# A change to a kernel

A Trainium2 kernel in raw Bass. Each change is traced through the code before it is run; then its result is given, and at the end why.

## The inputs

From the reference program:

~~~python
kernel_name = 'mk_gnn_resnorm_d1_gnn_r8_ec00a8'
~~~

The reference program's inputs, by name, type and shape:

~~~text
x: float32 [6250, 128]
src: int32 [200000]
dst: int32 [200000]
edge_attr_128: float32 [200000, 128]
L0_gnn_Wq: float32 [8, 128, 16]
L0_gnn_Wk: float32 [8, 128, 16]
L0_gnn_Wv: float32 [8, 128, 16]
L0_gnn_Wke: float32 [8, 128, 16]
L0_gnn_Wve: float32 [8, 128, 16]
L0_gnn_gq: float32 [8, 16]
L0_gnn_bq: float32 [8, 16]
L0_gnn_gk: float32 [8, 16]
L0_gnn_bk: float32 [8, 16]
L0_gnn_gv: float32 [8, 16]
L0_gnn_bv: float32 [8, 16]
L0_gnn_gke: float32 [8, 16]
L0_gnn_bke: float32 [8, 16]
L0_gnn_gve: float32 [8, 16]
L0_gnn_bve: float32 [8, 16]
L0_gnn_relk_W: float32 [32, 16]
L0_gnn_relk_b: float32 [16]
L0_gnn_relk_g: float32 [16]
L0_gnn_relk_beta: float32 [16]
L0_gnn_relv_W: float32 [32, 16]
L0_gnn_relv_b: float32 [16]
L0_gnn_relv_g: float32 [16]
L0_gnn_relv_beta: float32 [16]
L0_gnn_z_W: float32 [16, 16]
L0_gnn_z_b: float32 [16]
L0_gnn_z_g: float32 [16]
L0_gnn_z_beta: float32 [16]
~~~

## The kernel

This version passes the check below. Parts that the changes do not touch are left out, as marked.

~~~python
import numpy as np
import concourse.bass as bass
from concourse import mybir
from contextlib import ExitStack
P = 128
N, E, F, H, D = 6250, 200000, 128, 8, 16
C = D - 1
HC = H * C
TILES = 4
GE = TILES * P
GROUPS = -(-E // GE)
KT = -(-E // (P * P))
# ... lines 13 to 16 left out
BLOCKS = -(-N // P)
# ... lines 18 to 20 left out
AW = 2 * F
# ... lines 22 to 31 left out
BATCH = 3
# ... lines 33 to 36 left out
FB = 4
ONES = 0x3F803F80
UNROLL = 12
PEEL = 24
STORE_LAG = 12
def edge_attention(nc, a, out):
    f32, bf16, i32, u32 = mybir.dt.float32, mybir.dt.bfloat16, mybir.dt.int32, mybir.dt.uint32
    ctx = ExitStack()
    with ctx:
        def sb(name, shape, dt=f32):
            return ctx.enter_context(nc.sbuf_tensor(name, shape, dt))
# ... lines 48 to 60 left out
        banks = ctx.enter_context(nc.psum_tensor("banks", [P, 8, 512], f32))
        bank = [banks[:, i, :] for i in range(8)]
        ident = sb("ident", [P, P])
        eps_c = sb("eps_c", [P, 1])
# ... lines 65 to 91 left out
        sems = edges(nc, a, dict(sems=sems, table=table, q_rank=q_rank, sums_d=sums_d, qk_d=qk_d, feat_d=feat_d, banks=banks, ident=ident,
                          w_edge=w_edge, cols=cols, rank_i=rank_i, nfeat=nfeat, feat=feat, eps_c=eps_c))
        mid.close()
        tail(nc, a, dict(sems=sems, qk_d=qk_d, fresh_d=fresh_d, lse_d=lse_d, sums_d=sums_d, chain_d=chain_d, banks=banks, bank=bank, ident=ident,
# ... lines 96 to 100 left out
    def sb(self, name, shape, dt=mybir.dt.float32):
        return self.scope.enter_context(self.nc.sbuf_tensor(name, shape, dt))
# ... lines 103 to 109 left out
def start(nc, a, t):
    f32, bf16, i32, u32 = mybir.dt.float32, mybir.dt.bfloat16, mybir.dt.int32, mybir.dt.uint32
    ALU, ACT, AX = mybir.AluOpType, mybir.ActivationFunctionType, mybir.AxisListType
    banks, bank, ident, table = t["banks"], t["bank"], t["ident"], t["table"]
    ph = Phase(nc)
    sb, sem = ph.sb, ph.sem
# ... lines 116 to 278 left out
    with nc.allow_non_contiguous_dma(reason="small weight and index layouts"), nc.Block(no_gpsimd_drain=True) as block:
        @block.sync
        def _(sp):
# ... lines 282 to 290 left out
            sp.dma_start(flat(src_i[0:LOW]), parts(a["src"], 0, LOW)).then_inc(s_src, 16)
            sp.wait_ge(s_lead, 2)
            sp.dma_start(flat(src_i[LOW:KF_P]), parts(a["src"], LOW, KF_P)).then_inc(s_src, 16)
            sp.dma_start(flat(src_i[KF_P:KF_P + 1])[:, 0:rest], a["src"][whole:E].rearrange("(o e) -> o e", o=1)).then_inc(s_src, 16)
# ... lines 295 to 313 left out
            for c in range(NP + 3):
# ... lines 315 to 342 left out
                if c == ZEROS_AT:
                    sp.wait_ge(s_pool2, MASKS + 4)
                    sp.dma_start(t["q_rank"][N:N + P, :], zero_q[:]).then_inc(s_st, 16)
                    sp.dma_start(t["sums_d"][ZERO_ROW:SUM_ROWS, :].rearrange("(k p) c -> p k c", p=P), zero_s[:].unsqueeze(1).to_broadcast([P, 1 + KT, AW])).then_inc(s_st, 16)
# ... lines 347 to 358 left out
        def _(pool):
# ... lines 360 to 367 left out
            g.memset(ident[:], 0.0).then_inc(s_pool, 1)
# ... lines 369 to 383 left out
            g.memset(t["eps_c"][:], EPS).then_inc(s_pool, 1)
# ... lines 385 to 442 left out
        def _(dve):
# ... lines 444 to 465 left out
            v.tensor_tensor(out=w_c[:].rearrange("p i (h d) -> p (i h) d", d=D),
                            in0=w_all[:].rearrange("p i (h d) -> p (i h) d", d=D),
                            in1=w_mean[:].unsqueeze(2).to_broadcast([P, 5 * H, D]), op=ALU.subtract).then_inc(s_wc, 1)
# ... lines 469 to 550 left out
            v.tensor_tensor(out=zbd[:], in0=mask[:], in1=small[:, 4:4 + D].unsqueeze(1).to_broadcast([P, H, D]), op=ALU.mult).then_inc(s_mat, 1)
# ... lines 552 to 560 left out
            v.tensor_copy(out=t["beta_row"][:].rearrange("o (h d) -> o h d", d=D), in_=t["rows16"][0:1, 2, :].unsqueeze(1).to_broadcast([1, H, D])).then_inc(s_nrow, 1)
            v.tensor_copy(out=t["zb_row"][:].rearrange("o (h d) -> o h d", d=D), in_=t["rows16"][0:1, 0, :].unsqueeze(1).to_broadcast([1, H, D])).then_inc(s_nrow, 1)
            def count(k):
# ... lines 564 to 568 left out
                link(v.tensor_tensor(out=cmp4[:, 0:nb, :], in0=hits[:, bs, 0:P], in1=n_f[:, bs].unsqueeze(2).to_broadcast([P, nb, P]), op=ALU.is_lt))
                link(v.tensor_copy(out=w_of[:, bs], in_=hits[:, bs, P]))
                v.tensor_reduce(out=cnt[:, bs], in_=cmp4[:, 0:nb, :], axis=AX.X, op=ALU.add).then_inc(s_cnt, 1)
# ... lines 572 to 621 left out
            for c in range(NP + 6):
# ... lines 623 to 638 left out
                if pair(n):
                    b, nb, rows = pair(n)
                    dve.wait_ge(s_qs, n + 1)
                    v.tensor_tensor(out=q[0:rows, n % 3, 0:nb, :], in0=q[0:rows, n % 3, 0:nb, :],
                                    in1=t["q_bias"][0:rows].unsqueeze(1).to_broadcast([rows, nb, F]), op=ALU.add).then_inc(s_q, 1)
                    dve.wait_ge(s_u, n + 1)
                    v.tensor_tensor(out=tb[0:rows, n % 3, 0:nb, :], in0=tb[0:rows, n % 3, 0:nb, :],
                                    in1=t["table_bias"][0:rows].unsqueeze(1).to_broadcast([rows, nb, 2 * HC]), op=ALU.add).then_inc(s_tb, 1)
                n = c - 2
                if pair(n):
# ... lines 649 to 653 left out
                    v.tensor_tensor(out=tb[0:rows, n % 3, 0:nb, :].rearrange("p b (h c) -> p b h c", c=C),
                                    in0=second[n % 2][0:rows, 0:nb * 2 * HC].rearrange("p (b h c) -> p b h c", b=nb, c=C),
                                    in1=rstd[0:rows, n % 2, 0:nb, H:3 * H].unsqueeze(3).to_broadcast([rows, nb, 2 * H, C]), op=ALU.mult).then_inc(s_u, 1)
# ... lines 657 to 659 left out
                    v.tensor_tensor(out=q[0:rows, n % 3, 0:nb, :].rearrange("p b (h d) -> p b h d", d=D),
                                    in0=first[n % 2][0:rows, 0:nb, 3 * HC:3 * HC + F].rearrange("p b (h d) -> p b h d", d=D),
                                    in1=rstd[0:rows, n % 2, 0:nb, 0:H].unsqueeze(3).to_broadcast([rows, nb, H, D]), op=ALU.mult).then_inc(s_qs, 1)
                n = c - 1
                if pair(n):
# ... lines 665 to 668 left out
                    v.tensor_reduce(out=var[0:rows, 0:nb, :], in_=sq[0:rows, 0:nb, :].rearrange("p b (h c) -> p b h c", c=C),
                                    axis=AX.X, op=ALU.add).then_inc(s_var, 1)
# ... lines 671 to 684 left out
        def _(act):
# ... lines 686 to 702 left out
            sc_.activation(dst_x[:, :, 0:P], dst_i[:], ACT.Copy).then_inc(s_dstx, 1)
            act.wait_ge(s_src, 16 * 3)
            sc_.activation(src_f, src_i[:], ACT.Copy).then_inc(s_srcf, 1)
            act.wait_ge(s_wt, 1)
            sc_.activation(w_ct[:, 0:4, :].rearrange("p i n -> p (i n)"), bank[0], ACT.Copy).then_inc(s_wtc, 1)
            sc_.activation(w_ct[:, 4, :], bank[1][:, 0:F], ACT.Copy).then_inc(s_wtc, 1)
            act.wait_ge(s_rank, 1)
            sc_.activation(feat[:, 0, :, :], rank[:], ACT.Copy).then_inc(s_f0, 1)
            act.wait_ge(s_srct, 1)
            by_part = t["cols"][:].rearrange("e (p k) -> e k p", k=KT)
            for i in range(4):
                n = min(4, KT - 4 * i)
                sc_.activation(by_part[:, 4 * i:4 * i + n, :], src_ps[i].rearrange("e (k p) -> e k p", p=P), ACT.Copy).then_inc(s_srcc, 1)
            act.wait_ge(s_prod, 1)
            sc_.activation(t["ends_f"][:], e16_ps, ACT.Copy).then_inc(s_wev, 1)
            by_head = lambda ap: ap.rearrange("p (h k c) -> p h k c", h=H, k=2)
            halves = lambda ap: ap.rearrange("p (k h c) -> p h k c", h=H, k=2)
            sc_.activation(t["w_node"][:, 0:HC], bank[5][:, 0:HC], ACT.Copy).then_inc(s_wev, 1)
            sc_.activation(by_head(t["w_node"][:, HC:3 * HC]), halves(bank[5][:, HC:3 * HC]), ACT.Copy).then_inc(s_wev, 1)
            sc_.activation(t["w_node"][:, 3 * HC:3 * HC + F], bank[5][:, 3 * HC:3 * HC + F], ACT.Copy).then_inc(s_wev, 1)
            sc_.activation(by_head(t["w_node"][:, 3 * HC + F:NW]), halves(bank[6][:, 0:2 * HC]), ACT.Copy).then_inc(s_wev, 1)
            sc_.activation(by_head(t["table_bias"][:]), halves(bank[6][:, 2 * HC:4 * HC]), ACT.Copy).then_inc(s_wev, 1)
            sc_.activation(t["q_bias"][:], bank[2][:, P:2 * P], ACT.Copy).then_inc(s_wev, 1)
            sc_.activation(t["zfold"][:], bank[2][:, 2 * P:3 * P], ACT.Copy).then_inc(s_wev, 1)
            sc_.activation(by_head(t["w_edge"][:, 0:2 * HC]), halves(bank[7][:, 0:2 * HC]), ACT.Copy).then_inc(s_wev, 1)
            sc_.activation(by_head(t["w_edge"][:, 2 * HC:4 * HC]), halves(bank[7][:, 2 * HC:4 * HC]), ACT.Copy).then_inc(s_wev, 1)
            for c in range(NP + 5):
                n = c - 2
                if pair(n):
# ... lines 732 to 735 left out
                    sc_.activation(lnv[0:rows, 0:nb, :], var[0:rows, 0:nb, :], ACT.Ln, bias=t["eps_c"][0:rows, 0:1], scale=1.0 / D).then_inc(s_ln, 1)
# ... lines 737 to 740 left out
                    sc_.activation(rstd[0:rows, n % 2, 0:nb, :], lnv[0:rows, 0:nb, :], ACT.Exp, scale=-0.5).then_inc(s_r, 1)
# ... lines 742 to 749 left out
                if pair(n):
# ... lines 751 to 754 left out
                    sc_.activation(xt[:, n % 2, 0:nb, 0:rows], x_ps[:, 0:nb * F].rearrange("p (c n) -> p c n", c=nb)[:, :, 0:rows], ACT.Copy).then_inc(s_xc, 1)
                n = c - 4
                if pair(n):
                    b, nb, rows = pair(n)
                    act.wait_ge(s_r1, n + 1)
                    sc_.activation(qp[0:rows, b:b + nb, F:2 * F], q1[0:rows, n % 2, 0:nb, :], ACT.Copy).then_inc(s_2, 1)
                n = c - 3
                if pair(n):
# ... lines 763 to 766 left out
                    sc_.activation(qp[0:rows, b:b + nb, 0:F], q[0:rows, n % 3, 0:nb, :], ACT.Copy).then_inc(s_1, 1)
                if c == FEAT_AT:
                    act.wait_ge(s_sqr, 1)
                    sc_.activation(feat[:, 1, :, :], sq_rank, ACT.Copy).then_inc(s_f1, 1)
        @block.tensor
        def _(pe):
# ... lines 773 to 781 left out
            for i in range(5):
                at = bank[0][:, i * F:(i + 1) * F] if i < 4 else bank[1][:, 0:F]
                last = nc.tensor.transpose(at, w_c[:, i, :], ident[:])
            last.then_inc(s_wt, 1)
            pe.wait_ge(s_srcf, 1)
            for k in range(KT):
                if k == KT - 1:
                    pe.wait_ge(s_wtc, 2)
                last = nc.tensor.transpose(src_ps[k // 4][:, (k % 4) * P:(k % 4 + 1) * P], src_f[:, k, :], ident[:])
# ... lines 791 to 800 left out
            nc.tensor.transpose(locT_ps[:, 0:P], loc[:, 0, KT - 1:KT], ident[:])
            nc.tensor.transpose(locT_ps[:, P:2 * P], loc[:, 1, KT - 1:KT], ident[:]).then_inc(s_locT, 1)
            pe.wait_ge(s_relt, 1)
            pe.wait_ge(s_sm, 16 * SMALLS)
            nc.tensor.transpose(col_ps, col_in[:], ident[0:10, 0:10]).then_inc(s_colT, 1)
# ... lines 806 to 837 left out
            for c in range(NP + 1):
# ... lines 839 to 851 left out
                if pair(n):
# ... lines 853 to 856 left out
                    for c2 in range(nb):
                        last = nc.tensor.transpose(x_ps[:, c2 * F:c2 * F + rows], xb[0:rows, n % XR, c2, :], ident[0:rows, 0:rows])
# ... lines 859 to 862 left out
                    nc.tensor.matmul(lbn_ps, identx[:, 2:P + 2], lb[:, 0:BLOCKS], start=True, stop=False)
                    nc.tensor.matmul(lbn_ps, corner[:], lb[0:1, 1:BLOCKS + 1], start=False, stop=True).then_inc(s_lbn, 1)
                    pe.wait_ge(s_here, 1)
                    nc.tensor.matmul(pre_ps[:, 0:BLOCKS], tri[:], here[:], start=True, stop=True)
                    nc.tensor.matmul(pre_ps[:, BLOCKS:2 * BLOCKS], ones[:], here[:], start=True, stop=True).then_inc(s_pre, 1)
    ph.close([])
    return ph.sems
def edges(nc, a, t):
    f32, bf16, i32, u32 = mybir.dt.float32, mybir.dt.bfloat16, mybir.dt.int32, mybir.dt.uint32
    ALU, ACT, AX = mybir.AluOpType, mybir.ActivationFunctionType, mybir.AxisListType
# ... lines 873 to 879 stand in the diff
    feat = t["feat"]
    gcol = sb("e_gcol", [P, FB, BATCH * TILES], i32)
    ysq = sb("e_ysq", [P, 2, TILES, 2 * HC])
    yvar = sb("e_yvar", [P, 2, TILES, 2 * H])
    yln = sb("e_yln", [P, TILES, 2 * H])
    yr = sb("e_yr", [P, 2, TILES, 2 * H])
# ... lines 886 to 895 stand in the diff
    oh = sb("e_oh", [P, OR, TILES, P])
    agg = sb("e_agg", [P, AG, TILES, AW])
    qkt = sb("e_qkt", [P, 2, P])
    y_ps, u_ps = banks[:, 0:2, 0:4 * HC], banks[:, 2:4, 0:4 * HC]
    eat_ps, qx_ps, agg_ps, misc = banks[:, 4, :], banks[:, 5, :], banks[:, 6, :], banks[:, 7, :]
    s_ea = [sem(f"ea_loaded{i}") for i in range(EA)]
    s_ft = [sem(f"features_cols_loaded{i}") for i in range(FB)]
    s_q = [sem(f"q_loaded{i}") for i in range(QR)]
    s_ga = [sem(f"gathered{i}") for i in range(RR)]
    s_sst = [sem(f"sums_stored{i}") for i in range(AG)]
    s_qst = [sem(f"qk_stored{i}") for i in range(2)]
    s_tr, s_eat = sem("ea_transposed"), sem("eat_copied")
    s_y, s_ysq, s_yv, s_yl, s_yr = sem("y_projected"), sem("y_squared"), sem("y_summed"), sem("y_ln"), sem("y_rstd")
    s_u, s_p, s_pt, s_psq = sem("u_projected"), sem("p_scaled"), sem("rows_added"), sem("p_squared")
    s_ohtp, s_oht, s_ohp, s_oh = sem("oht_coded"), sem("oht_ready"), sem("oh_coded"), sem("oh_ready")
    s_qx, s_pq, s_z, s_zl, s_zr = sem("q_expanded"), sem("pq_ready"), sem("z_summed"), sem("z_ln"), sem("z_rstd")
    s_qk0, s_qk, s_w2, s_h, s_zw = sem("qk_dot"), sem("qk_ready"), sem("w2_ready"), sem("h_ready"), sem("z_weight")
    s_agg, s_ags = sem("summed_to_ranks"), sem("sums_copied")
    s_qkt, s_qktc, s_init = sem("qk_transposed"), sem("qkt_copied"), sem("edges_init")
    INIT = 2
    def every(eng, body, last):
        for c in range(PEEL):
            body(c, 0, False)
        turns = (GROUPS - 1 - PEEL) // UNROLL
        with eng.Fori(0, turns) as i:
            for u in range(UNROLL):
                body(PEEL + u, i, True)
        for c in range(PEEL + UNROLL * turns, last):
            body(c, 0, False)
    def use(x, i, ring):
        return (UNROLL // ring) * i + (x // ring + 1)
    def batch(x, i):
        return (UNROLL // BATCH) * i + x // BATCH
    def is_group(x, loop):
        return loop or 0 <= x < GROUPS
    nc.clear_and_free_semaphores(t["sems"])
    def is_batch_end(x, loop):
        return is_group(x, loop) and (x % BATCH == BATCH - 1 or (not loop and x == GROUPS - 1))
    def groups_in(x, loop):
        return BATCH if loop or x % BATCH == BATCH - 1 else x % BATCH + 1
    with nc.Block(no_gpsimd_drain=True) as block:
        @block.sync
        def _(sp):
            r_used = sp.alloc_register("sp_used")
            r_w = [sp.alloc_register(f"sp_first_rank{j}") for j in range(TILES)]
            def body(c, i, loop):
                if is_group(c, loop):
                    n, k = UNROLL * i + c, c % EA
                    if loop or c >= EA:
                        sp.wait_ge(s_tr, n - EA + 1)
                    if loop or c < GROUPS - 1:
# ... lines 947 to 953 left out
                    if c % BATCH == 0:
                        b, kb = batch(c, i), (c // BATCH) % FB
                        if loop or c >= BATCH * FB:
                            used = c - BATCH * (FB - 1)
                            if loop:
                                sp.reg_alu(r_used, n, BATCH * (FB - 1), ALU.subtract)
# ... lines 960 to 962 left out
                        sp.dma_start(feat[0:3, kb, :], t["feat_d"][:, bass.ds(BE * b, BE)]).then_inc(s_ft[kb], 16)
                        sp.dma_start(gcol[:, kb, :], t["cols"][:, bass.ds(BATCH * TILES * b, BATCH * TILES)]).then_inc(s_ft[kb], 16)
                x = c - 1
                if is_group(x, loop):
                    n, k = UNROLL * i + x, x % QR
                    sp.reg_load(r_w, t["rank_i"][0:1, bass.ds(TILES * n, TILES)])
                    first = [sp.snap(r_w[j], min_val=0, max_val=N) for j in range(TILES)]
                    if loop or x >= QR:
                        sp.wait_ge(s_qx, n - QR + 1)
# ... lines 972 to 974 left out
                if is_group(x, loop):
                    n, k = UNROLL * i + x, x % AG
# ... lines 977 to 979 left out
                if is_batch_end(x, loop):
                    b, kb, ng = batch(x, i), (x // BATCH) % 2, groups_in(x, loop)
                    sp.wait_ge(s_qktc, b + 1)
                    sp.dma_start(t["qk_d"][:, bass.ds(BE * b, GE * ng)].rearrange("h (t e) -> t h e", e=P), qkt[0:H * TILES * ng, kb, :]).then_inc(s_qst[kb], 16)
            every(sp, body, GROUPS + STORE_LAG)
            for k in range(AG):
                sp.wait_ge(s_sst[k], 16 * len(range(k, GROUPS, AG)))
            for k in range(2):
                sp.wait_ge(s_qst[k], 16 * len(range(k, BATCHES, 2)))
        @block.tensor
        def _(pe):
            def sums(x, i, loop, half):
                if is_group(x, loop):
                    n = UNROLL * i + x
                    if half == 0:
                        pe.wait_ge(s_h, n + 1)
                        pe.wait_ge(s_qk, n + 1)
                        pe.wait_ge(s_oh, n + 1)
                    if half or loop or x >= 1:
                        pe.wait_ge(s_ags, 2 * n + half)
                    for j in (2 * half, 2 * half + 1):
                        last = nc.tensor.matmul(agg_ps[:, (j % 2) * AW:(j % 2 + 1) * AW], oh[:, x % OR, j, :],
                                                hh[:, x % HR, j, :, :, :].rearrange("p h s d -> p (h s d)"), start=True, stop=True)
                    last.then_inc(s_agg, 1)
            def project(x, i, at, out_ps, s_out):
                for j in range(TILES):
                    last = nc.tensor.matmul(out_ps[:, j // 2, (j % 2) * 2 * HC:(j % 2 + 1) * 2 * HC], eat[:, x % 4, j * P:(j + 1) * P],
                                            t["w_edge"][:, at:at + 2 * HC], start=True, stop=True)
                last.then_inc(s_out, 1)
            def body(c, i, loop):
                x = c - 4
                if is_group(x, loop):
                    n, kb = UNROLL * i + x, (x // BATCH) % FB
                    pe.wait_ge(s_ft[kb], 32 * (i + (x // BATCH) // FB + 1))
                    if loop or x >= 2:
# ... lines 1015 to 1032 stand in the diff
                    pe.wait_ge(s_eat, n + 1)
# ... lines 1034 to 1045 stand in the diff
                    last.then_inc(s_ohp, 1)
                    pe.wait_ge(s_q[k], 64 * use(x, i, QR))
                    if loop or x >= 1:
                        pe.wait_ge(s_pq, n)
                    for j in range(TILES):
                        for part in range(3):
# ... lines 1052 to 1075 stand in the diff
                if is_group(x, loop):
                    n, k = UNROLL * i + x, x % AG
                    act.wait_ge(s_agg, 2 * n + half + 1)
                    if half == 0 and (loop or x >= AG):
                        act.wait_ge(s_sst[k], 16 * (use(x, i, AG) - 1))
                    nc.scalar.activation(agg[:, k, 2 * half:2 * half + 2, :].rearrange("p j c -> p (j c)"), agg_ps, ACT.Copy).then_inc(s_ags, 1)
            def body(c, i, loop):
                x = c - 4
                if is_group(x, loop):
                    n = UNROLL * i + x
                    act.wait_ge(s_ohtp, n + 1)
                    if loop or x >= 2:
                        act.wait_ge(s_qx, n - 1)
                    nc.scalar.activation(oht[:, x % 2, :], misc, ACT.Relu).then_inc(s_oht, 1)
                if is_group(c, loop):
                    n = UNROLL * i + c
                    act.wait_ge(s_tr, n + 1)
# ... lines 1093 to 1099 stand in the diff
                    act.wait_ge(s_pt, n + 1)
                    if loop or x >= ZR:
                        act.wait_ge(s_z, n - ZR + 1)
                    nc.scalar.activation(z[:, x % ZR, :, 0:2 * H, 0:C], p[:, k, :, :, :, 0:C].rearrange("p t h k c -> p t (h k) c"), ACT.Square).then_inc(s_psq, 1)
                x = c - 1
                if is_group(x, loop):
                    n = UNROLL * i + x
                    act.wait_ge(s_y, n + 1)
                    if loop or x >= 2:
                        act.wait_ge(s_yv, n - 1)
                    nc.scalar.activation(ysq[:, x % 2, :, :].rearrange("p (b t) c -> p b (t c)", b=2), y_ps, ACT.Square).then_inc(s_ysq, 1)
                x = c - 3
                if is_group(x, loop):
                    n = UNROLL * i + x
                    act.wait_ge(s_yv, n + 1)
                    if loop or x >= 1:
                        act.wait_ge(s_yr, n)
                    nc.scalar.activation(yln[:], yvar[:, x % 2, :, :], ACT.Ln, bias=t["eps_c"][:, 0:1], scale=1.0 / D).then_inc(s_yl, 1)
                x = c - 5
                if is_group(x, loop):
                    n = UNROLL * i + x
                    act.wait_ge(s_ohp, n + 1)
# ... lines 1122 to 1127 stand in the diff
                    act.wait_ge(s_yl, n + 1)
                    if loop or x >= 2:
                        act.wait_ge(s_p, n - 1)
                    nc.scalar.activation(yr[:, x % 2, :, :], yln[:], ACT.Exp, scale=-0.5).then_inc(s_yr, 1)
                x = c - 7
                if is_group(x, loop):
                    n = UNROLL * i + x
# ... lines 1135 to 1159 stand in the diff
            last_node = pool.alloc_register("last_node")
            nodes_less_2 = pool.to_reg(N - 2)
            def body(c, i, loop):
                x = c - 3
                if is_group(x, loop):
                    n, k, kb = UNROLL * i + x, x % RR, (x // BATCH) % FB
                    pool.wait_ge(s_ft[kb], 32 * (i + (x // BATCH) // FB + 1))
                    if loop or x >= RR:
                        pool.wait_ge(s_pt, n - RR + 1)
                    pool.reg_add(last_node, nodes_less_2, 1)
                    for j in range(TILES):
                        at = (x % BATCH) * TILES + j
                        g.indirect_dma_start(out=rows[:, k, j, :], out_offset=None, in_=table,
                                             in_offset=bass.IndirectOffsetOnAxis(ap=gcol[:, kb, at:at + 1].bitcast(u32), axis=0),
                                             bounds_check=last_node, oob_is_err=True).then_inc(s_ga[k], 16)
            every(pool, body, GROUPS + 3)
        @block.vector
        def _(dve):
            v = nc.vector
            v.memset(p[:, :, :, :, :, C:D], 1.0).then_inc(s_init, 1)
            v.memset(hh[:, :, :, :, 0, C:D], 1.0).then_inc(s_init, 1)
            dve.wait_ge(s_init, INIT)
            def body(c, i, loop):
                x = c - 5
                if is_group(x, loop):
                    n, k = UNROLL * i + x, x % PR
                    dve.wait_ge(s_ga[x % RR], 64 * use(x, i, RR))
# ... lines 1187 to 1199 stand in the diff
                    dve.wait_ge(s_pt, n + 1)
                    dve.wait_ge(s_qx, n + 1)
                    if loop or x >= ZR:
                        dve.wait_ge(s_z, n - ZR + 1)
# ... lines 1204 to 1210 stand in the diff
                    if loop or x >= HR:
                        dve.wait_ge(s_agg, 2 * (n - HR) + 2)
                        dve.wait_ge(s_qkt, batch(x - HR, i) + 1)
                    v.tensor_tensor(out=hh[:, x % HR, :, :, 1, C], in0=qk0[:], in1=z[:, x % ZR, :, 2 * H:3 * H, C], op=ALU.add).then_inc(s_qk, 1)
                x = c - 6
                if is_group(x, loop):
# ... lines 1217 to 1234 stand in the diff
                    dve.wait_ge(s_yr, n + 1)
                    dve.wait_ge(s_u, n + 1)
                    if loop or x >= PR:
                        dve.wait_ge(s_h, n - PR + 1)
                        dve.wait_ge(s_psq, n - PR + 1)
                    v.tensor_tensor(out=p[:, k, :, :, :, 0:C].rearrange("p (b t) h k c -> p b (t h k) c", b=2),
# ... lines 1241 to 1253 stand in the diff
                    n = UNROLL * i + x
                    dve.wait_ge(s_ysq, n + 1)
# ... lines 1256 to 1262 stand in the diff
    f32, bf16, i32, u32 = mybir.dt.float32, mybir.dt.bfloat16, mybir.dt.int32, mybir.dt.uint32
    ALU, ACT, AX = mybir.AluOpType, mybir.ActivationFunctionType, mybir.AxisListType
    ident, rows16, banks, bank = t["ident"], t["rows16"], t["banks"], t["bank"]
    ZG, ZBETA = 1, 2
    NSUB = 14
    SUB = CE // NSUB
    TIL = SUB // P
    HALF_E = SUB // 2
    RS, LR = 4, 2
    PARTS = [(0, 1), (1, 4), (4, 9), (9, NSUB)]
    UNITS, HALF = 2 * KT, KT * P
# ... lines 1274 to 1280 left out
    sb, sem = ph.sb, ph.sem
# ... lines 1282 to 1287 left out
    sums = sb("t_sums", [P, BLOCKS, AW])
    flat = sums[:].rearrange("p b c -> p (b c)")
# ... lines 1290 to 1328 left out
    zr, zn, yc, agt = ring(2), ring(2), ring(2), ring(2)
# ... lines 1330 to 1364 left out
        both = pair.rearrange("p k (b s f) -> p k b s f", b=2, s=2)[:, :, :, part, :]
# ... lines 1366 to 1370 left out
    with nc.allow_non_contiguous_dma(reason="rows of 512 bytes"), nc.Block(no_gpsimd_drain=True) as block:
        @block.gpsimd
        def _(pool):
# ... lines 1374 to 1385 left out
            def add_beta(n):
                if turn(n):
                    nb, rows = turn(n)
                    pool.wait_ge(s_xl[n % XBR], 16 * (n // XBR + 1))
                    g.tensor_tensor(out=xb[n % XBR][0:rows, 0:nb, :], in0=xb[n % XBR][0:rows, 0:nb, :],
                                    in1=beta_b[0:rows, :].unsqueeze(1).to_broadcast([rows, nb, F]), op=ALU.add).then_inc(s["xb"], 1)
            for k in range(KT):
                pool.wait_ge(s_cbc, k // 2 + 1)
                g.indirect_dma_start(out=t["sums_d"], out_offset=bass.IndirectOffsetOnAxis(ap=t["carry_idx"][:, k:k + 1].bitcast(u32), axis=0),
# ... lines 1395 to 1397 left out
            def gather_sums(n):
                if turn(n):
                    for b in range(NBK * n, NBK * n + turn(n)[0]):
                        g.indirect_dma_start(out=sums[:, b, :], out_offset=None, in_=t["sums_d"],
                                             in_offset=bass.IndirectOffsetOnAxis(ap=t["sum_idx"][:, b:b + 1].bitcast(u32), axis=0),
# ... lines 1403 to 1414 left out
            for n in range(TURNS):
# ... lines 1416 to 1418 left out
                for b in range(nb):
                    g.indirect_dma_start(out=lg[n % 3][:, b, :], out_offset=None, in_=t["lse_d"],
                                         in_offset=bass.IndirectOffsetOnAxis(ap=idx[:, NBK * n + b:NBK * n + b + 1].bitcast(u32), axis=0),
# ... lines 1422 to 1458 left out
        def _(dve):
# ... lines 1460 to 1471 left out
            link(v.tensor_tensor(out=ge, in0=t["end_pos"][:].unsqueeze(2).to_broadcast([P, BLOCKS, CHUNKS + 1]),
                                 in1=thr[:].unsqueeze(1).to_broadcast([P, BLOCKS, CHUNKS + 1]), op=ALU.is_ge))
            link(v.tensor_tensor(out=oc[:], in0=ge[:, :, 0:CHUNKS], in1=ge[:, :, 1:CHUNKS + 1], op=ALU.subtract))
            link(v.tensor_reduce(out=nc_[:], in_=ge[:, :, 1:CHUNKS + 1], axis=AX.X, op=ALU.add))
            link(v.scalar_tensor_tensor(out=nc_[:], in0=nc_[:], scalar=-float(CE), in1=t["end_pos"][:], op0=ALU.mult, op1=ALU.add))
            link(v.tensor_copy(out=idx[:], in_=nc_[:]))
            link(v.tensor_tensor(out=ge[:, :, 0:CHUNKS], in0=t["first_pos"][:, 0:BLOCKS].unsqueeze(2).to_broadcast([P, BLOCKS, CHUNKS]),
                                 in1=thr[:, 0:CHUNKS].unsqueeze(1).to_broadcast([P, BLOCKS, CHUNKS]), op=ALU.is_lt))
            link(v.tensor_tensor(out=ocx[:, 0:BLOCKS, 1:CHUNKS], in0=oc[:, :, 1:CHUNKS], in1=ge[:, :, 1:CHUNKS], op=ALU.mult))
            link(v.tensor_reduce(out=nc_[:], in_=ocx[:, 0:BLOCKS, 1:CHUNKS], axis=AX.X, op=ALU.add))
            link(v.tensor_scalar(out=ocx[:, 0:BLOCKS, 0], in0=nc_[:], scalar1=-1.0, scalar2=1.0, op0=ALU.mult, op1=ALU.add))
            v.tensor_scalar(out=nident[:], in0=ident[:], scalar1=-1.0, scalar2=None, op0=ALU.mult).then_inc(s_oc, 1)
# ... lines 1484 to 1490 left out
            link(v.scalar_tensor_tensor(out=cen[:, 0, :, :], in0=same_b[:, :, 0:1].to_broadcast([P, H, D]), scalar=-1.0 / D,
                                        in1=ident[:].rearrange("p (h d) -> p h d", d=D), op0=ALU.mult, op1=ALU.add))
            v.tensor_tensor(out=cen[:, 1, :, :], in0=cen[:, 0, :, :], in1=rows16[:, ZG, :].unsqueeze(1).to_broadcast([P, H, D]), op=ALU.mult).then_inc(s_cen, 1)
# ... lines 1494 to 1554 left out
            v.tensor_tensor(out=b_col[:], in0=same_b[:, :, 0], in1=bank[7][:, 3 * P:3 * P + 1].to_broadcast([P, H]), op=ALU.mult).then_inc(s_bc, 1)
            dve.wait_ge(s_rep, 1)
            v.tensor_tensor(out=bdl[:], in0=same_b[:], in1=bank[7][:, 3 * P + H:3 * P + 2 * H].unsqueeze(1).to_broadcast([P, CB, H]), op=ALU.mult).then_inc(s_bdl, 1)
# ... lines 1558 to 1562 left out
            for c in range(TURNS + 6):
# ... lines 1564 to 1573 left out
                if turn(n):
# ... lines 1575 to 1579 left out
                    v.tensor_tensor(out=hc(lt[rr, 0:nb, :]), in0=hc(lg[n % 3][rr, 0:nb, :]),
                                    in1=oc[rr, bs, :].unsqueeze(2).to_broadcast([rows, nb, H, CHUNKS]), op=ALU.mult).then_inc(s["lt"], 1)
                n = c - 3
                if turn(n):
# ... lines 1584 to 1588 left out
                    v.tensor_reduce(out=var[rr, 0:nb, :], in_=hd(zq[rr, 0:nb, :]), axis=AX.X, op=ALU.add).then_inc(s["var"], 1)
# ... lines 1590 to 1599 left out
                if turn(n):
# ... lines 1601 to 1605 left out
                    v.tensor_reduce(out=la[n % 2][rr, 0:nb, :], in_=hc(lt[rr, 0:nb, :]), axis=AX.X, op=ALU.add).then_inc(s["la"], 1)
                n = c - 4
                if turn(n):
# ... lines 1609 to 1615 left out
                    v.tensor_tensor(out=out_.rearrange("p (k b) (h d) -> p k (b h) d", k=2, d=D) if whole else hd(out_)[:, 0, :, :],
                                    in0=centred(n, rr, nb, 1).rearrange("p k b (h d) -> p k b h d", d=D) if whole else centred(n, rr, nb, 1).rearrange("p b (h d) -> p (b h) d", d=D),
                                    in1=(r_.rearrange("p (k b) h -> p k (b h)", k=2).unsqueeze(3).to_broadcast([rows, 2, 2 * H, D]) if whole
                                         else r_[:, 0, :].unsqueeze(2).to_broadcast([rows, H, D])), op=ALU.mult).then_inc(s["zn"], 1)
                n = c - 1
                if turn(n):
# ... lines 1622 to 1627 left out
                    v.tensor_tensor(out=hd(a1[rr, 0:nb, :]), in0=hs(sums[rr, bs, :])[:, :, :, 0, :],
                                    in1=lse[rr, 0:nb, :].unsqueeze(3).to_broadcast([rows, nb, H, D]), op=ALU.mult).then_inc(s["a1"], 1)
# ... lines 1630 to 1648 left out
                if turn(n):
# ... lines 1650 to 1654 left out
                    v.tensor_tensor(out=hd(ag[rr, 0:nb, :]), in0=hs(sums[rr, bs, :])[:, :, :, 1, :], in1=hd(a1[rr, 0:nb, :]), op=ALU.subtract).then_inc(s["ag"], 1)
                n = c - 4
                if turn(n):
# ... lines 1658 to 1660 left out
                    v.tensor_reduce(out=m1[rr, 0:nb], in_=y[rr, 0:nb, :], axis=AX.X, op=ALU.add).then_inc(s["m1"], 1)
                n = c - 5
                if turn(n):
# ... lines 1664 to 1668 left out
                    v.tensor_reduce(out=v1[rr, 0:nb], in_=yq[rr, 0:nb, :], axis=AX.X, op=ALU.add).then_inc(s["v1"], 1)
# ... lines 1670 to 1680 left out
        def _(act):
            flags = t["fresh_d"].rearrange("(c e) -> c e", e=CE)
            for k, (a0, a1_) in enumerate(PARTS):
                act.dma_start(fresh[:, a0 * SUB:a1_ * SUB], flags[:, a0 * SUB:a1_ * SUB].unsqueeze(0).to_broadcast([H, CHUNKS, (a1_ - a0) * SUB])).then_inc(s_x[k], 16)
# ... lines 1685 to 1693 left out
            sc_.activation(zb_col[:], bank[7][:, 0:1], ACT.Copy).then_inc(s_biasc, 1)
            sc_.activation(beta_b[:], bank[7][:, P:2 * P], ACT.Copy).then_inc(s_biasc, 1)
            act.wait_ge(s_oct, 1)
            sc_.activation(ocxt[:, 0:4, :].rearrange("p g n -> p (g n)"), bank[4][:, 0:4 * P], ACT.Copy).then_inc(s_occ, 1)
            sc_.activation(ocxt[:, 4:GROUPS_C, :].rearrange("p g n -> p (g n)"), bank[5][:, 0:(GROUPS_C - 4) * P], ACT.Copy).then_inc(s_occ, 1)
            def ln_of(k):
                act.wait_ge(s_s, k + 1)
                sc_.activation(ratio[:, k % RS, :], x[:, k * SUB:(k + 1) * SUB], ACT.Ln).then_inc(s_ln, 1)
            def copy_lse(k):
# ... lines 1703 to 1707 left out
                sc_.activation(lse_sb[:, k % LR, 0:4, :].rearrange("p t c -> p (t c)"), bank[4][:, 0:4 * P], ACT.Copy).then_inc(s_lc, 1)
                sc_.activation(lse_sb[:, k % LR, 4:TIL, :].rearrange("p t c -> p (t c)"), bank[5][:, 0:(TIL - 4) * P], ACT.Copy).then_inc(s_lc, 1)
            for k in range(NSUB):
                lo, hi = k * SUB, (k + 1) * SUB
                if k == 2:
                    for kk in range(SETS):
                        n = min(4, UNITS - 4 * kk)
                        act.wait_ge(s_ct, kk + 1)
                        sc_.activation(xt_t[:, 4 * kk * P:(4 * kk + n) * P], bank[6 + kk % 2][:, 0:n * P], ACT.Copy).then_inc(s_cc, 1)
                if k == 5:
                    for kk in range(SETS):
                        n = min(4, UNITS - 4 * kk) // 2
                        act.wait_ge(s_cb, kk + 1)
                        sc_.activation(back[:, 2 * kk:2 * kk + n, :].rearrange("p k c -> p (k c)"), bank[6 + kk % 2][:, 0:n * AW], ACT.Copy).then_inc(s_cbc, 1)
                act.wait_ge(s_e, k + 1)
                sc_.activation(x[:, lo:hi].rearrange("p (b e) -> p b e", b=2), banks[:, 2 * (k % 2):2 * (k % 2) + 2, 0:HALF_E], ACT.Exp).then_inc(s_xe, 1)
                act.wait_ge(s_d, k + 1)
                sc_.activation(ratio[:, k % RS, :], ratio[:, k % RS, :], ACT.Exp).then_inc(s_xd, 1)
# ... lines 1726 to 1730 left out
            sc_.activation(ab, ab, ACT.Exp).then_inc(s_abx, 1)
# ... lines 1732 to 1736 left out
            sc_.activation(ln_s, sc, ACT.Ln).then_inc(s_lns, 1)
            copy_lse(NSUB - 1)
            for c in range(TURNS + 6):
                n = c - 4
                if turn(n):
# ... lines 1742 to 1746 left out
                    sc_.activation(lnv[rr, 0:nb, :], var[rr, 0:nb, :], ACT.Ln, bias=t["eps_c"][rr, 0:1], scale=1.0 / D).then_inc(s["lnv"], 1)
                n = c - 4
                if turn(n):
# ... lines 1750 to 1754 left out
                    sc_.activation(r[n % 2][rr, 0:nb, :], lnv[rr, 0:nb, :], ACT.Exp, scale=-0.5).then_inc(s["r"], 1)
                n = c - 6
                if turn(n):
# ... lines 1758 to 1762 left out
                    sc_.activation(l1[rr, 0:nb], v1[rr, 0:nb], ACT.Ln, bias=t["eps_c"][rr, 0:1], scale=1.0 / F).then_inc(s["l1"], 1)
# ... lines 1764 to 1766 left out
                    sc_.activation(r1[n % 2][rr, 0:nb], l1[rr, 0:nb], ACT.Exp, scale=-0.5).then_inc(s["r1"], 1)
# ... lines 1768 to 1786 left out
                if turn(n):
# ... lines 1788 to 1792 left out
                    sc_.activation(zr[n % 2][:, 0:nb, rr], bank[1 + n % 2][:, 0:nb * rows].rearrange("p (b n) -> p b n", n=rows),
                                   ACT.Relu, bias=zb_col[:, 0:1], scale=1.0).then_inc(s["relu"], 1)
                n = c
                if turn(n):
# ... lines 1797 to 1801 left out
                    sc_.activation(lex[rr, 0:nb, :], lab[rr, 0:nb, :], ACT.Exp, scale=-1.0).then_inc(s["lex"], 1)
                n = c
                if turn(n):
# ... lines 1805 to 1809 left out
                    sc_.activation(lln[rr, 0:nb, :], lex[rr, 0:nb, :], ACT.Ln, bias=t["one_c"][rr, 0:1], scale=1.0).then_inc(s["lln"], 1)
                n = c - 1
                if turn(n):
# ... lines 1813 to 1817 left out
                    sc_.activation(agt[n % 2][:, 0:nb, rr], bank[0][:, 0:nb * P].rearrange("p (b n) -> p b n", n=P)[:, :, rr], ACT.Copy).then_inc(s["agt"], 1)
# ... lines 1819 to 1836 left out
        def _(pe):
# ... lines 1838 to 1855 left out
            for k in range(NSUB):
# ... lines 1857 to 1878 left out
                if k == 4:
                    pe.wait_ge(s_cs, 2)
                    pe.wait_ge(s_cc, SETS)
                    for kk in range(SETS):
                        if kk >= 2:
                            pe.wait_ge(s_cbc, kk - 1)
                        for j in range(min(4, UNITS - 4 * kk)):
                            tile, half = divmod(4 * kk + j, 2)
                            src = half * HALF + tile * P
# ... lines 1888 to 1892 left out
            nc.tensor.transpose(bank[7][0:1, P:2 * P], ends[:, 1:2], ident[:]).then_inc(s_tp, 1)
# ... lines 1894 to 1897 left out
            nc.tensor.transpose(bank[7][0:1, 2 * P:3 * P], ends[:, 2:3], ident[:]).then_inc(s_tp, 1)
# ... lines 1899 to 1957 left out
~~~

## The check

Each version is built for the chip and then run in the instruction-level simulator with its race detector on. The run must end, and the outputs must be finite and agree with the reference within bounds. A version can fail by a data race, a semaphore race, a deadlock, NaN or inf, wrong values, a read of memory that it has not written, or a refusal by the build. The simulator fills memory that was never written with NaN and refuses most reads of bytes that still belong to an earlier tile. The race detector takes semaphore waits and drains, with what follows from them, as order. Queue order serves between TensorE's matmuls and transposes, except in the row-tile case below; on another engine it does not order a compute instruction's write after an earlier compute instruction's read, whatever the distance. It also counts as data races, when nothing orders them, two engines on one PSUM bank and 32-partition quadrant, reads included; two matmuls from different row tiles of one tiling mode into one bank and quadrant; and two Pool instructions in which different Q7 cores both read or both write the same 16 partitions, the cores being counted from each operand's start partition. A wait on an engine's compute instruction covers its earlier compute instructions. Most reads of SBUF or PSUM bytes last written under another tensor's name are refused, padding included.

## Change 1, to the kernel above

~~~diff
--- before.py
+++ after.py
@@ -873,7 +873,7 @@
     table, banks, ident = t["table"], t["banks"], t["ident"]
     ph = Phase(nc)
     sb, sem = ph.sb, ph.sem
-    EA, QR, RR, PR, HR, OR, AG, ZR = 4, 6, 3, 6, 6, 6, 4, 3
+    EA, QR, RR, PR, HR, OR, AG, ZR, WR = 4, 6, 3, 6, 6, 6, 4, 4, 4
     ea = sb("e_ea", [P, EA, TILES, F])
     eat = sb("e_eat", [P, 4, GE])
     qw = sb("e_q", [P, QR, TILES, 3 * F], bf16)
@@ -886,10 +886,10 @@
     rows = sb("e_rows", [P, RR, TILES, 2 * HC])
     p = sb("e_p", [P, PR, TILES, H, 2, D])
     z = sb("e_z", [P, ZR, TILES, 3 * H, D])
-    zs = sb("e_zs", [P, 2, TILES, 3 * H])
+    zs = sb("e_zs", [P, WR, TILES, 3 * H])
     zln = sb("e_zln", [P, TILES, 2 * H])
-    zr = sb("e_zr", [P, 2, TILES, H])
-    zw = sb("e_zw", [P, 2, TILES, H, 2])
+    zr = sb("e_zr", [P, WR, TILES, H])
+    zw = sb("e_zw", [P, WR, TILES, H, 2])
     qk0 = sb("e_qk0", [P, TILES, H])
     hh = sb("e_h", [P, HR, TILES, H, 2, D])
     oht = sb("e_oht", [P, 2, GE], bf16)
@@ -1015,18 +1015,18 @@
                         pe.wait_ge(s_oh, n - 1)
                     elif x == 1:
                         pe.wait_ge(s_oht, 1)
-                    if loop or x >= 6 + BATCH - 1:
-                        pe.wait_ge(s_qktc, batch(x - 6 - (BATCH - 1), i) + 1)
                     nc.tensor.matmul(misc, t["nfeat"][:], feat[:, kb, (x % BATCH) * GE:(x % BATCH + 1) * GE], start=True, stop=True).then_inc(s_ohtp, 1)
                 if is_group(c, loop):
                     n, k = UNROLL * i + c, c % EA
                     pe.wait_ge(s_ea[k], 16 * use(c, i, EA) if loop or c < GROUPS - 1 else 16 * use(c, i, EA) + 16)
                     if loop or c >= 1:
                         pe.wait_ge(s_eat, n)
+                    if loop or c >= 11 + BATCH - 1:
+                        pe.wait_ge(s_qktc, batch(c - 11 - (BATCH - 1), i) + 1)
                     for j in range(TILES):
                         last = nc.tensor.transpose(eat_ps[:, j * P:(j + 1) * P], ea[:, k, j, :], ident[:])
                     last.then_inc(s_tr, 1)
-                sums(c - 9, i, loop, 0)
+                sums(c - 10, i, loop, 0)
                 x = c - 1
                 if is_group(x, loop):
                     n = UNROLL * i + x
@@ -1034,12 +1034,21 @@
                     if loop or x >= 1:
                         pe.wait_ge(s_ysq, n)
                     project(x, i, 0, y_ps, s_y)
+                x = c - 10
+                if is_batch_end(x, loop):
+                    n, ng = UNROLL * i + x, groups_in(x, loop)
+                    x0 = x - (ng - 1)
+                    pe.wait_ge(s_qk, n + 1)
+                    pe.wait_ge(s_eat, UNROLL * i + c + 1 if is_group(c, loop) else GROUPS)
+                    if loop or x >= BATCH:
+                        pe.wait_ge(s_qktc, batch(x, i))
+                    h0 = x0 % HR
+                    src = hh[:, h0:h0 + ng, :, :, 1, C].rearrange("p g t h -> p (g t h)")
+                    nc.tensor.transpose(eat_ps[0:H * TILES * ng, 0:P], src, ident[:]).then_inc(s_qkt, 1)
                 x = c - 5
                 if is_group(x, loop):
                     n, k, kb = UNROLL * i + x, x % QR, (x // BATCH) % FB
                     pe.wait_ge(s_oht, n + 2 if loop or x < GROUPS - 1 else n + 1)
-                    if not loop and x == GROUPS - 1:
-                        pe.wait_ge(s_qktc, (x - 5 - (BATCH - 1)) // BATCH + 1)
                     for j in range(TILES):
                         at = (x % BATCH) * GE + j * P
                         last = nc.tensor.matmul(misc[:, j * P:(j + 1) * P], feat[:, kb, at:at + P], t["nfeat"][:], start=True, stop=True)
@@ -1052,24 +1061,14 @@
                             last = nc.tensor.matmul(qx_ps[:, j * F:(j + 1) * F], oht[:, x % 2, j * P:(j + 1) * P],
                                                     qw[:, k, j, part * F:(part + 1) * F], start=(part == 0), stop=(part == 2))
                     last.then_inc(s_qx, 1)
-                sums(c - 9, i, loop, 1)
+                sums(c - 10, i, loop, 1)
                 x = c - 3
                 if is_group(x, loop):
                     n = UNROLL * i + x
                     if loop or x >= 1:
                         pe.wait_ge(s_p, n)
                     project(x, i, 2 * HC, u_ps, s_u)
-                x = c - 9
-                if is_batch_end(x, loop):
-                    n, ng = UNROLL * i + x, groups_in(x, loop)
-                    x0 = x - (ng - 1)
-                    pe.wait_ge(s_oh, n + 5 if loop or x + 5 <= GROUPS else GROUPS)
-                    if loop or x >= BATCH:
-                        pe.wait_ge(s_qktc, batch(x, i))
-                    h0 = x0 % HR
-                    src = hh[:, h0:h0 + ng, :, :, 1, C].rearrange("p g t h -> p (g t h)")
-                    nc.tensor.transpose(misc[0:H * TILES * ng, 0:P], src, ident[:]).then_inc(s_qkt, 1)
-            every(pe, body, GROUPS + 9)
+            every(pe, body, GROUPS + 10)
         @block.scalar
         def _(act):
             def copy_sums(x, i, loop, half):
@@ -1093,7 +1092,7 @@
                     if loop or c >= 4:
                         act.wait_ge(s_u, n - 3)
                     nc.scalar.activation(eat[:, c % 4, :], eat_ps, ACT.Copy).then_inc(s_eat, 1)
-                copy_sums(c - 9, i, loop, 0)
+                copy_sums(c - 10, i, loop, 0)
                 x = c - 5
                 if is_group(x, loop):
                     n, k = UNROLL * i + x, x % PR
@@ -1122,6 +1121,13 @@
                     if loop or x >= OR:
                         act.wait_ge(s_agg, 2 * (n - OR) + 2)
                     nc.scalar.activation(oh[:, x % OR, :, :].rearrange("p j n -> p (j n)"), misc, ACT.Relu).then_inc(s_oh, 1)
+                x = c - 10
+                if is_batch_end(x, loop):
+                    b, kb, ng = batch(x, i), (x // BATCH) % 2, groups_in(x, loop)
+                    act.wait_ge(s_qkt, b + 1)
+                    if loop or x // BATCH >= 2:
+                        act.wait_ge(s_qst[kb], 16 * (2 * i + (x // BATCH) // 2))
+                    nc.scalar.activation(qkt[0:H * TILES * ng, kb, :], eat_ps[0:H * TILES * ng, 0:P], ACT.Copy).then_inc(s_qktc, 1)
                 x = c - 3
                 if is_group(x, loop):
                     n = UNROLL * i + x
@@ -1135,25 +1141,18 @@
                     act.wait_ge(s_z, n + 1)
                     if loop or x >= 1:
                         act.wait_ge(s_zw, n)
-                    nc.scalar.activation(zln[:], zs[:, x % 2, :, 0:2 * H], ACT.Ln, bias=t["eps_c"][:, 0:1], scale=1.0 / D).then_inc(s_zl, 1)
-                copy_sums(c - 9, i, loop, 1)
+                    nc.scalar.activation(zln[:], zs[:, x % WR, :, 0:2 * H], ACT.Ln, bias=t["eps_c"][:, 0:1], scale=1.0 / D).then_inc(s_zl, 1)
+                copy_sums(c - 10, i, loop, 1)
                 x = c - 7
                 if is_group(x, loop):
                     n = UNROLL * i + x
                     act.wait_ge(s_zl, n + 1)
-                    if loop or x >= 2:
-                        act.wait_ge(s_qk0, n - 1)
-                        act.wait_ge(s_h, n - 1)
-                    nc.scalar.activation(zr[:, x % 2, :, :], zln[:, :, 0:2 * H:2], ACT.Exp, scale=-0.5).then_inc(s_zr, 1)
-                    nc.scalar.activation(zw[:, x % 2, :, :, 0], zln[:, :, 1:2 * H:2], ACT.Exp, scale=-0.5).then_inc(s_zw, 1)
-                x = c - 9
-                if is_batch_end(x, loop):
-                    b, kb, ng = batch(x, i), (x // BATCH) % 2, groups_in(x, loop)
-                    act.wait_ge(s_qkt, b + 1)
-                    if loop or x // BATCH >= 2:
-                        act.wait_ge(s_qst[kb], 16 * (2 * i + (x // BATCH) // 2))
-                    nc.scalar.activation(qkt[0:H * TILES * ng, kb, :], misc[0:H * TILES * ng, 0:P], ACT.Copy).then_inc(s_qktc, 1)
-            every(act, body, GROUPS + 9)
+                    if loop or x >= WR:
+                        act.wait_ge(s_qk0, n - WR + 1)
+                        act.wait_ge(s_h, n - WR + 1)
+                    nc.scalar.activation(zr[:, x % WR, :, :], zln[:, :, 0:2 * H:2], ACT.Exp, scale=-0.5).then_inc(s_zr, 1)
+                    nc.scalar.activation(zw[:, x % WR, :, :, 0], zln[:, :, 1:2 * H:2], ACT.Exp, scale=-0.5).then_inc(s_zw, 1)
+            every(act, body, GROUPS + 10)
         @block.gpsimd
         def _(pool):
             g = nc.gpsimd
@@ -1187,13 +1186,13 @@
                     dve.wait_ge(s_p, n + 1)
                     v.tensor_tensor(out=p[:, k, :, :, :, 0:C].rearrange("p t h k c -> p (t h k) c"), in0=p[:, k, :, :, :, 0:C].rearrange("p t h k c -> p (t h k) c"),
                                     in1=rows[:, x % RR, :, :].rearrange("p t (h c) -> p (t h) c", c=C), op=ALU.add).then_inc(s_pt, 1)
-                x = c - 8
+                x = c - 9
                 if is_group(x, loop):
                     n = UNROLL * i + x
                     dve.wait_ge(s_zr, n + 1)
                     if loop or x >= 1:
                         dve.wait_ge(s_qk, n)
-                    v.tensor_tensor(out=qk0[:], in0=zs[:, x % 2, :, 2 * H:3 * H], in1=zr[:, x % 2, :, 0:H], op=ALU.mult).then_inc(s_qk0, 1)
+                    v.tensor_tensor(out=qk0[:], in0=zs[:, x % WR, :, 2 * H:3 * H], in1=zr[:, x % WR, :, 0:H], op=ALU.mult).then_inc(s_qk0, 1)
                 x = c - 6
                 if is_group(x, loop):
                     n, k = UNROLL * i + x, x % PR
@@ -1204,7 +1203,7 @@
                         dve.wait_ge(s_qk, n - ZR + 1)
                     v.tensor_tensor(out=z[:, x % ZR, :, 2 * H:3 * H, :], in0=p[:, k, :, :, 0, :],
                                     in1=qx_ps.rearrange("p (t h d) -> p t h d", t=TILES, d=D), op=ALU.mult).then_inc(s_pq, 1)
-                x = c - 8
+                x = c - 9
                 if is_group(x, loop):
                     n = UNROLL * i + x
                     dve.wait_ge(s_qk0, n + 1)
@@ -1217,18 +1216,18 @@
                     n = UNROLL * i + x
                     dve.wait_ge(s_psq, n + 1)
                     dve.wait_ge(s_pq, n + 1)
-                    if loop or x >= 2:
-                        dve.wait_ge(s_zl, n - 1)
-                        dve.wait_ge(s_qk0, n - 1)
-                    v.tensor_reduce(out=zs[:, x % 2, :, :], in_=z[:, x % ZR, :, :, 0:C], axis=AX.X, op=ALU.add).then_inc(s_z, 1)
-                x = c - 8
+                    if loop or x >= WR:
+                        dve.wait_ge(s_zl, n - WR + 1)
+                        dve.wait_ge(s_qk0, n - WR + 1)
+                    v.tensor_reduce(out=zs[:, x % WR, :, :], in_=z[:, x % ZR, :, :, 0:C], axis=AX.X, op=ALU.add).then_inc(s_z, 1)
+                x = c - 9
                 if is_group(x, loop):
                     n = UNROLL * i + x
                     dve.wait_ge(s_qk, n + 1)
                     dve.wait_ge(s_zw, n + 1)
-                    if loop or x >= 2:
-                        dve.wait_ge(s_h, n - 1)
-                    v.tensor_tensor(out=zw[:, x % 2, :, :, 1], in0=hh[:, x % HR, :, :, 1, C], in1=zw[:, x % 2, :, :, 0], op=ALU.mult).then_inc(s_w2, 1)
+                    if loop or x >= WR:
+                        dve.wait_ge(s_h, n - WR + 1)
+                    v.tensor_tensor(out=zw[:, x % WR, :, :, 1], in0=hh[:, x % HR, :, :, 1, C], in1=zw[:, x % WR, :, :, 0], op=ALU.mult).then_inc(s_w2, 1)
                 x = c - 4
                 if is_group(x, loop):
                     n, k = UNROLL * i + x, x % PR
@@ -1241,13 +1240,13 @@
                                     in0=u_ps.rearrange("p b (h c) -> p b h c", c=C),
                                     in1=yr[:, x % 2, :, :].rearrange("p (b t) h -> p b (t h)", b=2).unsqueeze(3).to_broadcast([P, 2, 4 * H, C]),
                                     op=ALU.mult).then_inc(s_p, 1)
-                x = c - 8
+                x = c - 9
                 if is_group(x, loop):
                     n, k = UNROLL * i + x, x % PR
                     dve.wait_ge(s_w2, n + 1)
                     v.tensor_tensor(out=hh[:, x % HR, :, :, :, 0:C].rearrange("p t h s c -> p (t h) s c"),
                                     in0=p[:, k, :, :, 1, 0:C].rearrange("p t h c -> p (t h) c").unsqueeze(2).to_broadcast([P, TILES * H, 2, C]),
-                                    in1=zw[:, x % 2, :, :, :].rearrange("p t h s -> p (t h) s").unsqueeze(3).to_broadcast([P, TILES * H, 2, C]),
+                                    in1=zw[:, x % WR, :, :, :].rearrange("p t h s -> p (t h) s").unsqueeze(3).to_broadcast([P, TILES * H, 2, C]),
                                     op=ALU.mult).then_inc(s_h, 1)
                 x = c - 2
                 if is_group(x, loop):
@@ -1256,7 +1255,7 @@
                     if loop or x >= 2:
                         dve.wait_ge(s_yl, n - 1)
                     v.tensor_reduce(out=yvar[:, x % 2, :, :], in_=ysq[:, x % 2, :, :].rearrange("p t (h c) -> p t h c", c=C), axis=AX.X, op=ALU.add).then_inc(s_yv, 1)
-            every(dve, body, GROUPS + 8)
+            every(dve, body, GROUPS + 9)
     ph.close([])
     return ph.sems
 def tail(nc, a, t, out):
~~~

### Trace

1. Hunks in order.
 - Rings: ZR goes 3 to 4, and a new WR=4 resizes `zs`, `zr`, `zw` from 2 slots.
 - PE front: the `s_qktc` wait before the `misc` matmul goes, and one before the `ea` transposes into `eat_ps` (bank 4) comes. `sums` moves from c-9 to c-10.
 - PE middle: the qk transpose moves to x=c-10, into `eat_ps`, with waits on `s_qk`, `s_eat`, `s_qktc`. The last-group `s_qktc` wait and the old `misc` transpose go. The PE count is GROUPS+10.
 - ACT: `copy_sums` at c-10, the qkt copy after the `oh` Relu and reading `eat_ps`, the WR indices and waits, and GROUPS+10.
 - DVE: qk0, qk, w2 and h go from c-8 to c-9, with WR indices and waits, and GROUPS+9.

2. Trip counts. GROUPS is 391, `turns` is 366//12 = 30, the loop covers c=24..383 and the tail runs from 384. PE and ACT reach c=400, so x=c-10 ends at 390. DVE reaches c=399, so x=c-9 ends at 390. In the loop the smallest x is 14. UNROLL 12 is a multiple of 3, 4 and 6, so the slot indices stay right. No group is dropped.

3. Does the `ea` transpose overwrite an uncopied qk result in bank 4? The first batch end is x=2 at c=12. At c=13 the guard `c >= 11 + BATCH - 1` holds and `batch(0,0)+1` = 1. At c=14 and 15, c-13 is 1 and 2, still 1; at c=16 it becomes 2, following x=5 at c=15. In the loop at c=24, i=1, the value is 4+11//3+1 = 8, which is batch 7, ending at group 23, transposed at global c=33; the present global c is 36, and the next end (26) comes at c=36, later on PE. Each overwrite waits for the copy.

4. Reverse direction: does the qk transpose overwrite an uncopied `ea` transpose? It waits `s_eat` to 12i+c+1, the copy of the very group transposed earlier in this body. For c=391..400 it waits for 391, all copies. Batch ends 389 and 390 fall at c=399 and 400; the second waits `s_qktc` for `batch(390)` = 130, so batch 129 has left. ACT's read waits `s_qkt` b+1. Bank 4 is therefore ordered both ways, and no other shown line uses it.

5. Can that wait form a cycle? PE body c issues the `ea` transposes, then `sums` half 0, y, the qk transpose, then `ohp`. ACT body c does oht, the eat copy, `copy_sums` half 0, ysq and then the `oh` Relu, which needs `ohp`; the eat copy precedes the `oh` Relu. It needs `s_tr`, already issued, and `s_u` n-3, from PE body c-1. The qkt copy follows the `oh` Relu, whose `ohp` comes after the qk transpose on PE, so both finish. It closes.

6. `sums(c-10)` needs `s_h` of group c-10, made by DVE body c-1. That body needs `zr` of c-10 (ACT body c-3), `s_qx` of c-7 (PE body c-2) and `s_u` of c-5 (PE body c-2). All producers are earlier bodies. PE's `s_pq` wait in body c is for group c-6 from DVE body c, which needs `s_qx` from PE body c-1. No circle.

7. Are six slots still enough with one more lag?
 - `oh`: group x is written in ACT body x+5 and waits `s_agg` 2(x-6)+2, made by PE body x+4.
 - `hh`: qk of x in DVE body x+9 waits the sums of x-6 (PE body x+4) and the qk transpose of the batch of x-6, ended by PE body x+6 at most.
 - `p`: group x in DVE body x+4 waits `s_h` for x-6, made in DVE body x+3. This is as tight as `oh`, but it precedes.

8. `z`: pq of x in DVE body x+6 overwrites x-4, read by qk in body x+5; the wait `s_qk` n-ZR+1 names it. The x of the reduce is unprinted, but its `s_psq`/`s_pq` waits allow no earlier body than x+6. `zs` waits `s_zl` and `s_qk0` at n-3, the latter from body x+5. `zr`/`zw` in ACT body x+7 wait `s_qk0` and `s_h` of x-4, also body x+5. The w2 write waits `s_h` n-3, and its reader h waits `s_w2`. Every read slot carries the same x%WR as its writer. These rings hold.

9. Removed waits on `misc`. The qk transpose has left bank 7. The nfeat matmul for x=c-4 keeps `s_oh` n-1, covering group c-6, the previous `misc` reader. `ohp` waits `s_oht` n+2. At the last group, x=390 at c=395, no nfeat matmul precedes, and the wait is only `s_oht` 391. Is the `oh` Relu of 389, in ACT body 394, finished? `sums(385,0)` in PE body 395 waits `s_ags` 770, the second half of group 384, copied in ACT body 394 after that Relu. The check says a wait on an engine's compute instruction covers its earlier compute instructions, so the overwrite is ordered.

10. Operands: the transpose takes 128 partitions by H*TILES*ng = 96 columns (32 for the last batch). `h0` is 0 or 3, so h0+3 stays within 6. The output is 96 rows by 128 fp32, 512 B of one bank; PSUM's page in the Trainium skill bounds a matmul output by one 2 KiB bank. Every qk column read was written, since `s_qk` n+1 covers the batch's earlier groups.

11. Stores: `copy_sums` of x in ACT body x+10 waits the store of x-4, and the qkt copy waits the store of two batches before. The SP body lines with their lag are left out; the sp count of GROUPS+STORE_LAG = 403 bodies points to lag 12, giving SP bodies x+8 and x+6. Both precede x+10, and those stores need ACT bodies x+6 and x+4.

12. Space: `z` adds 6144 B, `zs` 768, `zr` 256, `zw` 512: 7680 B a partition. The total cannot be formed because allocations are left out; this stays the residual risk.

13. Weighing: the riskiest new access is the qk transpose into `eat_ps`. `pe.wait_ge(s_eat, UNROLL * i + c + 1 ...)` closes it on one side and `pe.wait_ge(s_qktc, batch(c - 11 - (BATCH - 1), i) + 1)` on the other. No printed line leads to a failure, so the forecast is a pass, with space the main doubt.

Verdict before the run: it passes the check (chance of passing: 87 in 100).

### Result

The version passed the check. It also gave the right result on a Trainium2 chip.

## Why change 1 passed

A near version failed with a data race:

~~~text
PsumBankConflict: PSUM bank conflict (core 0): Activation READ(banks) and the earlier PE WRITE(banks) both use PSUM bank 4, partitions 0-31, and nothing orders them: the earlier instruction is PE instruction #519 and engine Activation is only synchronized with PE instructions through #512.
Prior Instruction I-4540 :  PE Matmult wait:S[qk_ready]>=3 out=[dt.float32@banks_set+2048:[[4096, 96], [1, 128]]] in=[dt.float32@ident_set:[[128, 128], [1, 128]], dt.float32@e_h_set+31:[[6144, 128], [32, 96]]] start_tensor_calc=True stop_tensor_calc=True is_transpose=True tile_size=(128, 128) tile_position=(0, 0)  update:S[qk_transposed]++1
[cut]
~~~

From that version to this one:

~~~diff
--- before.py
+++ after.py
@@ -1040,6 +1040,5 @@
                     x0 = x - (ng - 1)
                     pe.wait_ge(s_qk, n + 1)
-                    if not loop and c >= GROUPS:
-                        pe.wait_ge(s_eat, GROUPS)
+                    pe.wait_ge(s_eat, UNROLL * i + c + 1 if is_group(c, loop) else GROUPS)
                     if loop or x >= BATCH:
                         pe.wait_ge(s_qktc, batch(x, i))
~~~

The riskiest place is bank 4, which the `ea` transposes and the batched qk transpose now share through `eat_ps`.

PE body 12 is the first to use both. It transposes `ea` group 12 into the bank, then the qk columns of batch 0 (x=2) over it, so ACT's `eat` copy of group 12 must come between. The line `pe.wait_ge(s_eat, UNROLL * i + c + 1 if is_group(c, loop) else GROUPS)` asks for 13 there. The wait before `project(x, i, 0, y_ps, s_y)`, at x=11, gives only 12.

The near version waited only when `not loop and c >= GROUPS`. Its message shows a PE Matmult with `is_transpose=True` and `wait:S[qk_ready]>=3`, which fits n=2 and c=12, reported against an Activation READ of PSUM bank 4. The READ's own instruction is not printed, but the only other ACT read of the bank in `edges`, the qkt copy, waits for `s_qkt`; so the pair is this qk transpose and the `eat` copy of group 12. The rule, one bank and quadrant needs order between two engines, comes from the message, and the Trainium skill's PSUM page agrees.

In the other direction, `pe.wait_ge(s_qktc, batch(c - 11 - (BATCH - 1), i) + 1)` asks for 1 at c=13, so the next `ea` transposes wait for the qk copy.

The trace in hindsight. The forecast was right. Step 4 decided it: the `s_eat` wait names the copy of the group transposed earlier in the same body, and the near version shows what its absence costs. Step 3 gives the other direction and step 5 the missing cycle; their numbers recount.

Step 4 is false in "no other shown line uses it": printed ACT lines of `tail` read `bank[4]`, which is the same PSUM bank; within `edges` no other shown line does.

Step 8 is false in "The x of the reduce is unprinted": the kernel prints `x = c - 6` and `if is_group(x, loop):` directly before the lines that stand in the diff. The reduce of x is therefore in body x+6.

Step 11 guessed both store lags from `STORE_LAG`, as those SP lines are left out. Step 12's 7680 B recounts, and the result settles that the total fits. The passes also settle the deadlock and store doubts for these inputs.

To carry over. When a second producer moves into a PSUM bank that another engine empties each turn, check that it waits for the copy of the latest contents, not the previous turn's, and that the next first-producer write waits for the second copy.
